# A change to a kernel

A Trainium2 kernel in raw Bass. Each change is traced through the code before it is run; then its result is given, and at the end why.

## The inputs

The reference program's inputs, by name, type and shape:

~~~text
x: float32 [6250, 256]
src: int32 [100000]
dst: int32 [100000]
edge_attr_64: float32 [100000, 64]
edge_weight: float32 [100000]
L0_gnn_weight: float32 [256, 256]
L0_gnn_attn_l: float32 [4, 64]
L0_gnn_attn_r: float32 [4, 64]
L1_gnn_W: float32 [256, 256]
L2_gnn_Wq: float32 [256, 256]
L2_gnn_bq: float32 [256]
L2_gnn_Wk: float32 [256, 256]
L2_gnn_bk: float32 [256]
L2_gnn_Wv: float32 [256, 256]
L2_gnn_bv: float32 [256]
L2_gnn_We: float32 [64, 32]
L2_gnn_be: float32 [32]
L2_gnn_Wo: float32 [256, 256]
L2_gnn_bo: float32 [256]
L2_gnn_ln1_g: float32 [256]
L2_gnn_ln1_b: float32 [256]
L2_gnn_ln2_g: float32 [256]
L2_gnn_ln2_b: float32 [256]
L2_gnn_W1: float32 [256, 1024]
L2_gnn_b1: float32 [1024]
L2_gnn_W2: float32 [1024, 256]
L2_gnn_b2: float32 [256]
L2_gnn_alpha: float32 [1]
L2_gnn_beta: float32 [1]
L3_gnn_W: float32 [256, 256]
L3_gnn_W_e: float32 [64, 256]
L3_gnn_att_src: float32 [8, 32]
L3_gnn_att_dst: float32 [8, 32]
L3_gnn_att_edge: float32 [8, 32]
L3_gnn_bias: float32 [256]
L3_gnn_gamma: float32 [256]
L3_gnn_beta: float32 [256]
~~~

## The kernel

This version passes the check below. Parts that the changes do not touch are left out, as marked.

~~~python
from contextlib import ExitStack
import numpy as np
import concourse.bass as bass
from concourse import mybir
P = 128
N, E, D, ED = 6250, 100000, 256, 64
NT = -(-N // P)
NPAD = NT * P
LAST_ROWS = N - (NT - 1) * P
ET = -(-E // P)
TAIL = E - (ET - 1) * P
UNROLL = 16
NS = -(-(ET + NT - 1) // UNROLL) * UNROLL
SB = -(-NS // P)
H, C = 8, D // 8
H0, C0 = 4, D // 4
C1 = C + 1
AW = H * C1
# ... lines 19 to 21 left out
G = P // H
# ... lines 23 to 38 left out
ds = bass.ds
class Kept:
    pass
def wait(eng, sem, value):
    if not isinstance(value, int) or value > 0:
        eng.wait_ge(sem, value)
def ticks(eng, total, unroll, lag, body, peel=1):
    groups = total // unroll
    for it in range(peel):
# ... lines 48 to 54 left out
def live(it, c, unroll, total):
    return not isinstance(it, int) or 0 <= it * unroll + c < total
# ... lines 57 to 60 left out
        self.eng, self.sem, self.n = eng, sem, 0
# ... lines 62 to 65 left out
def walk_tables(nc, k, src, dst, ew):
    with ExitStack() as c:
        sb = lambda name, shape, dt=F32: c.enter_context(nc.sbuf_tensor(name, shape, dt))
        sem = lambda name: c.enter_context(nc.semaphore(name))
# ... lines 70 to 89 left out
        before = sb("before", [P, NT])
# ... lines 91 to 333 left out
def globals_of(nc, c):
    sb = lambda name, shape, dt=F32: c.enter_context(nc.sbuf_tensor(name, shape, dt))
    c.enter_context(nc.allow_non_contiguous_dma(reason="a few small strided loads of indices and columns"))
    k = Kept()
    k.got = [c.enter_context(nc.semaphore(f"got{n}")) for n in range(8)]
# ... lines 339 to 345 left out
    k.iota = sb("iota", [P, P])
    k.iota_i = sb("iota_i", [P, P], I32)
    k.ones = sb("ones", [1, P])
    k.drel = sb("drel", [P, NS])
# ... lines 350 to 369 left out
def row_stats(nc, tag, k, x, kept=False):
    TG = 7
    rs, nb = (k.rs_x, k.nb_x) if kept else (k.rs, k.nb)
    with ExitStack() as c:
        sb = lambda name, shape, dt=F32: c.enter_context(nc.sbuf_tensor(f"{tag}_{name}", shape, dt))
        sem = lambda name: c.enter_context(nc.semaphore(f"{tag}_{name}"))
# ... lines 376 to 398 left out
def normalized(nc, tag, k, x, y, func, rs, nb, stats):
    with nc.semaphore(f"{tag}_norm") as s_norm, nc.Block() as block:
        @block.scalar
        def _(act):
            def body(it, u):
                t = it * 7 + u
                nc.scalar.activation(y[:, ds(t * D, D)], x[:, ds(t * D, D)], func, bias=nb[:, ds(t, 1)],
                                     scale=rs[:, ds(t, 1)]).then_inc(s_norm, 1)
# ... lines 407 to 416 left out
def project(nc, tag, k, x, func, outs):
    U = 4
# ... lines 419 to 421 left out
    with ExitStack() as c:
        sb = lambda name, shape, dt=F32: c.enter_context(nc.sbuf_tensor(f"{tag}_{name}", shape, dt))
        sem = lambda name: c.enter_context(nc.semaphore(f"{tag}_{name}"))
# ... lines 425 to 432 left out
        with nc.Block() as block:
            @block.scalar
            def _(act):
                def body(it, u):
                    t = it * U + u
                    if live(it, u, U, NT):
                        wait(act, s_t, t - 1)
                        nc.scalar.activation(z[:, u % 2, :], x[:, ds(t * D, D)], func, bias=k.nb[:, ds(t, 1)],
                                             scale=k.rs[:, ds(t, 1)]).then_inc(s_z, 1)
                    r = u - 2
                    if live(it, r, U, NT):
# ... lines 444 to 447 left out
                        for m, (w, b, width, col, st, target) in enumerate(outs):
                            scale = 1.0 if col is None else col[:, ds(s, 1)]
# ... lines 450 to 502 left out
def aggregate(nc, tag, k, table, weights):
    R, W, LAG = 8, 4, 2
    width = AW if weights else D
    with ExitStack() as c:
        sb = lambda name, shape, dt=F32: c.enter_context(nc.sbuf_tensor(f"{tag}_{name}", shape, dt))
        sem = lambda name: c.enter_context(nc.semaphore(f"{tag}_{name}"))
        idx = sb("ag_idx", [P, 2, UNROLL // 2], I32)
        got = sb("ag_got", [P, R, width])
        sel = sb("ag_sel", [P, W, P])
        wgt = sb("ag_wgt", [P, W, AW]) if weights else None
        cur = sb("ag_cur", [P, W, AW])
        pa = [c.enter_context(nc.psum_tensor(f"{tag}_ag_p{n}", [P, 512], F32)) for n in range(W)]
        s_idx, s_turn, s_got = sem("ag_si"), sem("ag_turn"), k.got
        s_rhs, s_mm, s_cur, s_acc, s_init = (sem("ag_rhs"), sem("ag_mm"), sem("ag_scur"), sem("ag_acc"),
                                             sem("ag_init"))
        s_used = s_rhs if weights else s_mm
        with nc.Block() as block:
# ... lines 520 to 564 left out
            def _(pe):
                def body(it, u):
# ... lines 567 to 572 left out
                    else:
                        pe.wait_ge(s_got[u % R], 16 * fills(it, u, UNROLL, R) + k.seen[u % R])
                        nc.tensor.matmul(pa[u % W][:, 0:D], sel[:, u % W, :], got[:, u % R, :],
                                         start=True, stop=True).then_inc(s_mm, 1)
                ticks(pe, NS, UNROLL, 0, body)
            @block.scalar
            def _(act):
                def body(it, u):
# ... lines 581 to 585 left out
                    act.wait_ge(s_cur, s + 1)
                    wait(act, s_acc, s)
                    nc.scalar.activation(k.acc[:, ds(act_j[0][u % 4] * AW, width)], cur[:, u % W, 0:width],
# ... lines 589 to 594 left out
def layer0_edges(nc, k, xr, src, dst, t0, al0):
    TG = 7
    W0 = D + H0
    with ExitStack() as c:
        sb = lambda name, shape, dt=F32: c.enter_context(nc.sbuf_tensor(name, shape, dt))
        sem = lambda name: c.enter_context(nc.semaphore(name))
# ... lines 601 to 604 left out
        lg = sb("l0_lg", [P, NT, H0])
# ... lines 606 to 609 left out
        s_ld, s_f, s_t, s_i = sem("l0_ld"), sem("l0_sf"), sem("l0_st"), sem("l0_si")
        s_got, s_ex, s_v, s_lg = k.got[0:NT // TG], sem("l0_ex"), sem("l0_v"), sem("l0_slg")
        with nc.Block() as block:
# ... lines 613 to 617 left out
            def _(pe):
                pe.wait_ge(s_f, 1)
# ... lines 620 to 630 left out
            def _(act):
                for g in range(NT // TG):
                    act.wait_ge(s_lg, g + 1)
                    ts = slice(g * TG, (g + 1) * TG)
                    nc.scalar.activation(lg[:, ts, :], lg[:, ts, :], ACT.Exp).then_inc(s_ex, 1)
            @block.vector
            def _(dve):
# ... lines 638 to 640 left out
                dve.sem_inc(s_f, 1)
# ... lines 642 to 644 left out
                bc = lambda a: a.unsqueeze(2).to_broadcast([P, TG, H0])
                for g in range(NT // TG):
                    ts = slice(g * TG, (g + 1) * TG)
                    lgg, mxg = lg[:, ts, :], mx[:, ts]
                    dve.wait_ge(s_got[g], k.seen[g] + 32 * TG)
                    v(nc.vector.tensor_tensor(lgg, al[:, ts, :], got[:, ts, D:W0], ALU.add))
                    v(nc.vector.scalar_tensor_tensor(out=lgg, in0=lgg, scalar=0.01, in1=lgg, op0=ALU.mult, op1=ALU.max))
                    v(nc.vector.tensor_reduce(mxg, lgg, AX.X, ALU.max))
                    v(nc.vector.tensor_tensor(lgg, lgg, bc(mxg), ALU.subtract))
                    dve.sem_inc(s_lg, 1)
                    dve.wait_ge(s_ex, g + 1)
                    v(nc.vector.tensor_reduce(mxg, lgg, AX.X, ALU.add))
                    v(nc.vector.reciprocal(mxg, mxg))
                    v(nc.vector.tensor_tensor(lgg, lgg, bc(mxg), ALU.mult))
                    rows = got[:, ts, 0:D].rearrange("p t (h d) -> p t h d", h=H0)
                    v(nc.vector.tensor_tensor(rows, rows, lgg.unsqueeze(3).to_broadcast([P, TG, H0, C0]), ALU.mult))
# ... lines 661 to 663 left out
                    v(nc.vector.tensor_tensor(xv, xv, tmp[:, :, :].unsqueeze(2).to_broadcast([P, TG, H0, C0]), ALU.add))
# ... lines 665 to 668 left out
def add_scaled(nc, k, xr):
    with nc.semaphore("as_v") as s_v, nc.Block() as block:
        @block.vector
        def _(dve):
            def body(it, u):
                t = it * 7 + u
                if live(it, u, 7, NT):
                    nc.vector.scalar_tensor_tensor(out=xr[:, ds(t * D, D)], in0=k.acc[:, ds(t * AW, D)],
                                                   scalar=k.dis[:, ds(t, 1)], in1=xr[:, ds(t * D, D)],
                                                   op0=ALU.mult, op1=ALU.add).then_inc(s_v, 1)
# ... lines 679 to 684 left out
def layer2_scores(nc, k, keys, queries, we, ef):
    R, W, EB = 8, 4, 4
    with ExitStack() as c:
        sb = lambda name, shape, dt=F32: c.enter_context(nc.sbuf_tensor(name, shape, dt))
        sem = lambda name: c.enter_context(nc.semaphore(name))
# ... lines 690 to 692 left out
        sel = sb("sc_sel", [P, W, P])
# ... lines 694 to 701 left out
        s_init, s_sel, s_tr, s_cp, s_q, s_key, s_prod, s_sc, s_ae = (
            sem("sc_init"), sem("sc_ssel"), sem("sc_str"), sem("sc_cp"), sem("sc_sq"), sem("sc_key"),
            sem("sc_sprod"), sem("sc_sc"), sem("sc_ae"))
        with nc.Block() as block:
# ... lines 706 to 723 left out
            def _(sp):
                base = [None]
                sp.wait_ge(s_init, 2)
                def body(it, u):
# ... lines 728 to 732 left out
                    wait(sp, s_tr, t - EB + 1)
# ... lines 734 to 736 left out
            def _(dve):
                heads = lambda a: a.rearrange("p (h c) -> p h c", h=H)
                def body(it, u):
                    t = it * UNROLL + u
                    if live(it, u, UNROLL, NS):
                        wait(dve, s_tr, t - W + 1)
                        nc.vector.tensor_scalar(sel[:, u % W, :], k.iota[:, :], k.drel[:, ds(t, 1)], None,
                                                ALU.is_equal).then_inc(s_sel, 1)
                    a = u - 3
                    if live(it, a, UNROLL, NS):
# ... lines 747 to 750 left out
                        nc.vector.tensor_tensor(
                            heads(prod[:, a % W, :]), heads(got[:, a % R, :]),
                            epr[:, a % W, :].unsqueeze(1).to_broadcast([P, H, C]), ALU.add).then_inc(s_key, 1)
                    b = u - 4
                    if live(it, b, UNROLL, NS):
                        s = it * UNROLL + b
                        dve.wait_ge(s_key, s + 1)
                        dve.wait_ge(s_q, s + 1)
                        nc.vector.tensor_tensor(prod[:, b % W, :], prod[:, b % W, :], pq[b % W][:, 0:D],
                                                ALU.mult).then_inc(s_prod, 1)
# ... lines 761 to 769 left out
            def _(pe):
                j = [None]
                def body(it, u):
                    t = it * UNROLL + u
                    if live(it, u, UNROLL, NS):
                        pe.wait_ge(s_sel, t + 1)
                        pe.wait_ge(s_ef[u % EB], 16 * fills(it, u, UNROLL, EB))
                        wait(pe, s_cp, t - 1)
                        nc.tensor.transpose(pt[u % 2][:, 0:P], sel[:, u % W, :], k.ident[:, :])
                        nc.tensor.transpose(pt[u % 2][:, P:2 * P], efr[:, u % EB, :], k.ident[:, :]).then_inc(s_tr, 1)
                    r = u - 1
                    if live(it, r, UNROLL, NS):
# ... lines 782 to 787 left out
                        pe.wait_ge(s_cp, s + 1)
# ... lines 789 to 792 left out
                        nc.tensor.matmul(pw[r % 2][:, 0:EW], tr[:, r % 2, P:2 * P], we, start=True,
                                         stop=True).then_inc(s_q, 1)
                ticks(pe, NS, UNROLL, 1, body)
            @block.scalar
            def _(act):
                def body(it, u):
                    t = it * UNROLL + u
                    if live(it, u, UNROLL, NS):
                        act.wait_ge(s_tr, t + 1)
                        wait(act, s_q, t - 1)
                        nc.scalar.activation(tr[:, u % 2, :], pt[u % 2][:, 0:2 * P], ACT.Copy).then_inc(s_cp, 1)
                    r = u - 2
                    if live(it, r, UNROLL, NS):
                        s = it * UNROLL + r
                        act.wait_ge(s_q, s + 1)
# ... lines 808 to 814 left out
def run_flags(nc, k):
    R, S = NS // CF, CF
    with ExitStack() as c:
        sb = lambda name, shape, dt=F32: c.enter_context(nc.sbuf_tensor(name, shape, dt))
        keys = [sb(f"rf_k{n}", [R, S, P]) for n in range(3)]
        flags = sb("rf_f", [R, S, RW])
        s_ld, s_v, s_st = (c.enter_context(nc.semaphore(n)) for n in ("rf_ld", "rf_v", "rf_st"))
        with nc.Block() as block:
            @block.vector
            def _(dve):
# ... lines 825 to 827 left out
                v(nc.vector.tensor_copy(k.hmask_t[:, :].rearrange("p (s h) -> p s h", h=H),
                                        k.ident[0:H, 0:H].unsqueeze(1).to_broadcast([H, G, H])))
# ... lines 830 to 833 left out
                v(nc.vector.tensor_scalar(own, own, -BIG, None, ALU.mult))
                v(nc.vector.tensor_scalar(later, later, -BIG, None, ALU.mult))
# ... lines 836 to 843 left out
                sp.wait_ge(s_v, 10)
                for h in range(H):
                    sp.dma_start(k.runs.ap().rearrange("(r s h) n -> r s h n", s=S, h=H)[:, :, h, :],
                                 flags[:, :, :]).then_inc(s_st, 16)
                sp.wait_ge(s_st, 16 * H)
def layer3_edges(nc, k, table, a_dst):
    U, LAG = 2 * G, 2
    FW = G * H
    half = 8
    with ExitStack() as c:
        sb = lambda name, shape, dt=F32: c.enter_context(nc.sbuf_tensor(name, shape, dt))
        sem = lambda name: c.enter_context(nc.semaphore(name))
# ... lines 856 to 861 stand in the diff
        lg = sb("le_lg", [P, FW])
        ex = sb("le_ex", [P, 2, FW])
        part = sb("le_part", [P, 2 * P])
        run = sb("le_run", [P, P])
        mx = sb("le_mx", [P, P])
        cols = sb("le_cols", [P, 4, G])
        heads = sb("le_heads", [H, 4, G])
        chain = sb("le_chain", [H, 2, 2, G + 1])
        ini = sb("le_ini", [P, 2, G])
        init = sb("le_init", [P, 2])
        rise = sb("le_rise", [H, 1])
        drop = sb("le_drop", [H, P])
        drop_row = sb("le_droprow", [1, H])
        fac_row = sb("le_facrow", [1, H])
        fac = sb("le_fac", [P, H])
        wgt = sb("le_wgt", [P, 2, AW])
        cur = sb("le_cur", [P, 4, AW])
        scaled = sb("le_scaled", [P, AW])
        ps = lambda name: c.enter_context(nc.psum_tensor(name, [P, 512], F32))
# ... lines 881 to 887 stand in the diff
        s_ld = [sem(f"le_ld{n}") for n in range(2)]
        STATS = ["add_src", "add_edge", "cols_f", "ones", "leaky", "mask", "scan", "scan_b", "cols", "heads", "carry",
                 "chain", "chain_b", "ini", "init", "run", "whole", "rise", "drop", "subtract", "fac_row", "fac"]
        MOVES = ["logits", "tails", "starts", "maxima", "drop", "factor"]
        stat = lambda b, name: b * len(STATS) + STATS.index(name) + 1
        move = lambda b, name: b * len(MOVES) + MOVES.index(name) + 1
        per_step = lambda a: a.rearrange("p (s h) -> p s h", h=H)
        rev = lambda a: a[:, ::-1]
        def group(it, u, tick, back):
            b, n = it * 2 + u // G - back, u // G - back
            if u % G != tick or not (not isinstance(it, int) or 0 <= b < NG):
                return None
            return b, n % 2, it + n // 2
        with nc.Block() as block:
            @block.sync
            def _(sp):
                def body(it, u):
                    if g := group(it, u, 0, 0):
                        b, par, pair = g
                        wait(sp, s_stat, stat(b - 2, "whole"))
                        sp.dma_start(ae[:, par, :], k.ae_dram.ap()[:, ds(b * FW, FW)]).then_inc(s_ld[par], 16)
                        sp.dma_start(flags[:, par, 0:RW], k.runs.ap()[ds(b * FW, FW), :]).then_inc(s_ld[par], 16)
# ... lines 910 to 913 left out
            def _(pool):
                def body(it, u):
                    t = it * U + u
                    if u % half == 0:
                        h = u // half
                        if u % G == 0:
                            wait(pool, s_stat, stat(it * 2 + u // G - 2, "add_src"))
# ... lines 921 to 929 left out
            def _(dve):
                for n in range(4):
                    nc.vector.memset(cur[:, n, :], 0.0)
                nc.vector.memset(chain[:, :, :, :], -BIG).then_inc(s_init, 1)
                dve.wait_ge(s_init, 1)
                def maxima(it, u, slot):
                    now = lambda tick, at, back=1: slot == at and group(it, u, tick, back)
                    own = lambda b, name: dve.wait_ge(s_stat, stat(b, name))
                    if g := now(6, 0):
                        b, par, pair = g
                        dve.wait_ge(s_got[par], pair * (16 * G) + (16 * G + k.seen[par]))
                        dve.wait_ge(s_q, b * 4 + 4)
                        wait(dve, s_ex, b)
                        last_cols = got[:, par * G:(par + 1) * G, :].rearrange("p s (h c) -> p s h c", h=H)[:, :, :, C]
                        nc.vector.tensor_tensor(per_step(lg[:, :]), last_cols, per_step(pq[:, 0:FW]),
                                                ALU.add).then_inc(s_stat, 1)
                    if g := now(6, 1):
                        b, par, pair = g
                        dve.wait_ge(s_ld[par], pair * 32 + 32)
                        own(b, "add_src")
                        nc.vector.tensor_tensor(lg[:, :], lg[:, :], ae[:, par, :], ALU.add).then_inc(s_stat, 1)
                        nc.vector.tensor_tensor(
                            cols[:, 0:2, :], flags[:, par, P + 1:RW].unsqueeze(2).to_broadcast([P, 2, G]),
                            k.smask[:, :].unsqueeze(1).to_broadcast([P, 2, G]), ALU.mult).then_inc(s_stat, 1)
                    if g := now(6, 2):
                        b, par, pair = g
                        last_cols = got[:, par * G:(par + 1) * G, :].rearrange("p s (h c) -> p s h c", h=H)[:, :, :, C]
                        nc.vector.memset(last_cols, 1.0).then_inc(s_stat, 1)
                        own(b, "add_edge")
                        nc.vector.scalar_tensor_tensor(out=lg[:, :], in0=lg[:, :], scalar=0.2, in1=lg[:, :],
                                                       op0=ALU.mult, op1=ALU.max).then_inc(s_stat, 1)
                    if g := now(7, 0):
                        b, par, pair = g
                        own(b, "leaky")
                        nc.vector.tensor_tensor(per_step(lg[:, :]), per_step(lg[:, :]),
                                                k.neg[:, ds(b * G, G)].unsqueeze(2).to_broadcast([P, G, H]),
                                                ALU.add).then_inc(s_stat, 1)
                    if g := now(8, 1):
                        b, par, pair = g
                        dve.wait_ge(s_pe, move(b, "logits"))
                        nc.vector.tensor_tensor_scan(part[:, 0:P], flags[:, par, 0:P], pb[:, 0:P], -BIG, ALU.add,
                                                     ALU.max).then_inc(s_stat, 1)
                    if g := now(8, 2):
                        b, par, pair = g
                        nc.vector.tensor_tensor_scan(rev(part[:, P:2 * P]), rev(flags[:, par, 1:P + 1]), rev(pb[:, 0:P]),
                                                     -BIG, ALU.add, ALU.max).then_inc(s_stat, 1)
                    if g := now(9, 0):
                        b, par, pair = g
                        own(b, "scan_b")
                        nc.vector.tensor_tensor(
                            cols[:, 2:4, :], part[:, P - 1:P + 1].unsqueeze(2).to_broadcast([P, 2, G]),
                            k.smask[:, :].unsqueeze(1).to_broadcast([P, 2, G]), ALU.mult).then_inc(s_stat, 1)
                    if g := now(10, 1):
                        b, par, pair = g
                        dve.wait_ge(s_pe, move(b, "tails"))
                        nc.vector.tensor_copy(heads[:, :, :], px[0:H, 0:4 * G].rearrange("p (a s) -> p a s", a=4)
                                              ).then_inc(s_stat, 1)
                        nc.vector.tensor_copy(chain[:, par, 0, 0:1], chain[:, 1 - par, 0, G:G + 1]).then_inc(s_stat, 1)
                    if g := now(10, 2):
                        b, par, pair = g
                        own(b, "carry")
                        nc.vector.tensor_tensor_scan(chain[:, par, 0, 1:G + 1], heads[:, 0, :], heads[:, 2, :],
                                                     chain[:, par, 0, 0:1], ALU.add, ALU.max).then_inc(s_stat, 1)
                        nc.vector.tensor_tensor_scan(rev(chain[:, par, 1, 0:G - 1]), rev(heads[:, 1, 1:G]),
                                                     rev(heads[:, 3, 1:G]), -BIG, ALU.add, ALU.max).then_inc(s_stat, 1)
                    if g := now(12, 0):
                        b, par, pair = g
                        dve.wait_ge(s_pe, move(b, "starts"))
                        nc.vector.tensor_tensor(
                            ini[:, :, :], px[:, 64:64 + 2 * G + 2].rearrange("p (a s) -> p a s", a=2)[:, :, 0:G],
                            k.smask[:, :].unsqueeze(1).to_broadcast([P, 2, G]), ALU.mult).then_inc(s_stat, 1)
                    if g := now(12, 1):
                        b, par, pair = g
                        own(b, "ini")
                        nc.vector.tensor_reduce(init[:, :], ini[:, :, :], AX.X, ALU.add).then_inc(s_stat, 1)
                    if g := now(12, 2):
                        b, par, pair = g
                        own(b, "init")
                        nc.vector.tensor_tensor_scan(run[:, :], flags[:, par, 0:P], pb[:, 0:P], init[:, 0:1], ALU.add,
                                                     ALU.max).then_inc(s_stat, 1)
                    if g := now(13, 0):
                        b, par, pair = g
                        own(b, "run")
                        nc.vector.tensor_tensor_scan(rev(mx[:, :]), rev(flags[:, par, 1:P + 1]), rev(run[:, :]),
                                                     init[:, 1:2], ALU.add, ALU.max).then_inc(s_stat, 1)
                    if g := now(13, 1):
                        b, par, pair = g
                        own(b, "whole")
                        nc.vector.tensor_tensor(rise[:, :], chain[:, par, 0, 0:1], mx[0:H, 0:1],
                                                ALU.subtract).then_inc(s_stat, 1)
                    if g := now(13, 2):
                        b, par, pair = g
                        own(b, "rise")
                        nc.vector.tensor_scalar_min(drop[:, :], rise[:, 0:1].to_broadcast([H, P]), 0.0
                                                    ).then_inc(s_stat, 1)
                    if g := now(15, 0):
                        b, par, pair = g
                        dve.wait_ge(s_pe, move(b, "maxima"))
                        nc.vector.tensor_tensor(lg[:, :], lg[:, :], pb[:, 0:FW], ALU.subtract).then_inc(s_stat, 1)
                    if g := now(15, 2):
# ... lines 1030 to 1040 stand in the diff
                        if u % G == 0:
                            dve.wait_ge(s_ex, it * 2 + u // G - 1)
                        wait(dve, s_mm, t - 1)
                        nc.vector.tensor_tensor(
                            wgt[:, u % 2, :].rearrange("p (h c) -> p h c", h=H),
                            got[:, u, :].rearrange("p (h c) -> p h c", h=H),
                            ex[:, u // G, (u % G) * H:(u % G + 1) * H].unsqueeze(2).to_broadcast([P, H, C1]),
                            ALU.mult).then_inc(s_rhs, 1)
                    maxima(it, u, 0)
                    r = a - LAG
                    if live(it, r, U, NS):
                        s = it * U + r
# ... lines 1053 to 1063 stand in the diff
                        wait(dve, s_acc, s - 3)
                        nc.vector.scalar_tensor_tensor(out=cur[:, r % 4, :], in0=before, scalar=k.same[:, ds(s, 1)],
# ... lines 1066 to 1077 stand in the diff
            def _(pe):
                pe_j = [None]
                def body(it, u):
                    a = u - U
                    if live(it, a, U, NS):
                        t = it * U + a
                        pe.wait_ge(s_rhs, t + 1)
                        wait(pe, s_cur, t - 3)
                        nc.tensor.matmul(pa[u % 4][:, 0:AW], sel[:, u, :], wgt[:, u % 2, :], start=True,
                                         stop=True).then_inc(s_mm, 1)
                    if g := group(it, u, 7, 1):
                        pe.wait_ge(s_stat, stat(g[0], "mask"))
                        nc.tensor.transpose(pb[:, 0:P], lg[:, :], k.ident[:, :]).then_inc(s_pe, 1)
                    if g := group(it, u, 9, 1):
                        pe.wait_ge(s_stat, stat(g[0], "cols"))
                        nc.tensor.matmul(px[0:H, 0:4 * G], k.hmask[:, :], cols[:, :, :].rearrange("p a s -> p (a s)"),
                                         start=True, stop=True).then_inc(s_pe, 1)
                    if g := group(it, u, 13, 1):
                        pe.wait_ge(s_stat, stat(g[0], "whole"))
                        nc.tensor.transpose(pb[:, 0:P], mx[:, :], k.ident[:, :]).then_inc(s_pe, 1)
                    n = u - 2
                    if live(it, n, U, NS):
                        pe.wait_ge(s_sel, it * U + n + 1)
                        if n % 4 == 0:
# ... lines 1102 to 1108 stand in the diff
                        if q % 4 == 0 or u == 0:
                            _, pe_j[0] = nc.values_load_multi_w_load_instructions(
                                k.step_j[0:1, ds(it * U + first, 4)], engines=(mybir.EngineType.PE,), min_val=0,
                                max_val=NT - 1,
                                skip_runtime_bounds_check_because="j(s) is clamped to the last node tile")
                        if q % 4 == 0:
                            pe.wait_ge(s_cp, f + 1)
                        if q % G == 0:
                            wait(pe, s_stat, stat(it * 2 + q // G - 1, "add_src"))
                        for m in (q % 4 * 2, q % 4 * 2 + 1):
                            o = (first + m) % G * H
                            for n in range(3):
# ... lines 1121 to 1123 left out
                        if q % 4 == 1:
                            last.then_inc(s_q, 1)
                    if g := group(it, u, 10, 1):
                        pe.wait_ge(s_stat, stat(g[0], "chain_b"))
                        nc.tensor.matmul(px[:, 64:64 + 2 * G + 2], k.hmask_t[:, :],
                                         chain[:, g[1], :, :].rearrange("p a s -> p (a s)"), start=True,
                                         stop=True).then_inc(s_pe, 1)
                    if g := group(it, u, 13, 1):
                        pe.wait_ge(s_stat, stat(g[0], "drop"))
                        nc.tensor.matmul(px[:, 160:160 + H], drop[:, :], k.ident[0:H, 0:H], start=True,
                                         stop=True).then_inc(s_pe, 1)
                    if g := group(it, u, 15, 1):
                        pe.wait_ge(s_stat, stat(g[0], "fac_row"))
                        nc.tensor.matmul(px[:, 192:192 + H], sel[0:1, g[1] * G, :], fac_row[:, :], start=True,
                                         stop=True).then_inc(s_pe, 1)
                ticks(pe, NS, U, U, body, 2)
            @block.scalar
# ... lines 1141 to 1152 stand in the diff
                        if r % 4 == 0 or u == 0:
                            _, act_j[0] = nc.values_load_multi_w_load_instructions(
                                k.step_j[0:1, ds(s - r % 4, 4)], engines=(mybir.EngineType.Activation,), min_val=0,
                                max_val=NT - 1,
                                skip_runtime_bounds_check_because="j(s) is clamped to the last node tile")
                        act.wait_ge(s_cur, s + 1)
# ... lines 1159 to 1174 stand in the diff
        k.seen[n] += 16 * G * (NG // 2)
def segment_softmax(nc, tag, k):
    NB4 = CB // 4
    with ExitStack() as c:
        sb = lambda name, shape, dt=F32: c.enter_context(nc.sbuf_tensor(f"{tag}_{name}", shape, dt))
        sem = lambda name: c.enter_context(nc.semaphore(f"{tag}_{name}"))
        seq, run = k.acc[:, 0:SEQ], k.acc[:, SEQ:2 * SEQ]
        kraw = k.acc[:, 0:SEQ + 2]
        new = sb("sm_new", [P, SEQ + 1])
        per = sb("sm_per", [P, CB * P])
        tail = sb("sm_tail", [P, 2])
# ... lines 1186 to 1191 left out
        s_key, s_v, s_per, s_t, s_seq, s_max, s_b, s_sub, s_ex = (
# ... lines 1193 to 1197 left out
        perh = lambda a: a.rearrange("p (c b) -> p c b", c=CH).unsqueeze(3).to_broadcast([P, CH, CB, H])
        edge4 = bch(k.edge[:, :])
        with nc.Block() as block:
            @block.sync
            def _(sp):
                for ch in range(CH):
                    sp.dma_start(kraw[ch * H:(ch + 1) * H, :],
                                 k.keys.ap()[P - 1 + ch * SEQ:P + 1 + (ch + 1) * SEQ]
                                 .rearrange("(a n) -> a n", a=1).to_broadcast([H, SEQ + 2])).then_inc(s_key, 16)
# ... lines 1207 to 1221 left out
            def _(dve):
                v = Chain(dve, s_v)
                v(nc.vector.tensor_tensor(perm, edge4, perh(k.weight[:, :]), ALU.mult))
# ... lines 1225 to 1228 left out
                v(nc.vector.tensor_scalar(new[:, :], new[:, :], -BIG, None, ALU.mult))
# ... lines 1230 to 1254 left out
                for g in range(NB4):
                    dve.wait_ge(s_b, g + 1)
                    nc.vector.tensor_tensor(per[:, g * 512:(g + 1) * 512], per[:, g * 512:(g + 1) * 512], pt[g % 4][:, :],
                                            ALU.subtract).then_inc(s_sub, 1)
# ... lines 1259 to 1275 left out
            def _(act):
# ... lines 1277 to 1280 left out
                for g in range(NB4):
                    act.wait_ge(s_sub, g + 1)
                    nc.scalar.activation(edge4[:, :, g * 4:(g + 1) * 4, :],
                                         per[:, g * 512:(g + 1) * 512].rearrange("p (b c h) -> p c b h", c=CH, h=H),
                                         ACT.Exp).then_inc(s_ex, 1)
                act.wait_ge(s_ex, NB4)
# ... lines 1287 to 1309 left out
def spread(a, rows=P):
    return a.rearrange("(a n) -> a n", a=1).to_broadcast([rows, a.shape[0]])
def column(a):
    return a.rearrange("(k p) -> p k", p=P)
def fold_gain(nc, k, name, w, width, gain, shift, bias, cols):
    with ExitStack() as c:
        sem = lambda n: c.enter_context(nc.semaphore(name + n))
        pb = [c.enter_context(nc.psum_tensor(f"{name}p{n}", [P, 512], F32)) for n in range(2)]
        s_mm, s_v = sem("mm"), sem("v")
        with nc.Block() as block:
            @block.tensor
            def _(pe):
# ... lines 1322 to 1330 left out
                last.then_inc(s_mm, 1)
            @block.vector
            def _(dve):
                v = Chain(dve, s_v)
                dve.wait_ge(s_mm, 1)
                if cols:
                    v(nc.vector.tensor_tensor(bias, bias, pb[0][:, 0:width // P], ALU.add))
                else:
                    v(nc.vector.tensor_tensor(bias, bias, pb[0][0:1, 0:width], ALU.add))
                for n in range(KT):
                    v(nc.vector.tensor_scalar(w[:, n, :], w[:, n, :], gain[:, n:n + 1], None, ALU.mult))
def attention_output(nc, k, y, wo, bo, alpha, rd):
    U = 4
    with ExitStack() as c:
        sb = lambda name, shape, dt=F32: c.enter_context(nc.sbuf_tensor(name, shape, dt))
        sem = lambda name: c.enter_context(nc.semaphore(name))
# ... lines 1347 to 1351 left out
        with nc.Block() as block:
            @block.vector
            def _(dve):
                def body(it, u):
                    t = it * U + u
                    if live(it, u, U, NT):
                        wait(dve, s_t, t - 1)
                        nc.vector.tensor_tensor(
                            a[:, u % 2, :].rearrange("p (h c) -> p h c", h=H),
                            k.acc[:, ds(t * AW, AW)].rearrange("p (h c) -> p h c", h=H)[:, :, 0:C],
                            rd[:, ds(t * H, H)].unsqueeze(2).to_broadcast([P, H, C]), ALU.mult).then_inc(s_a, 1)
                    r = u - 2
                    if live(it, r, U, NT):
                        s = it * U + r
                        dve.wait_ge(s_o, s + 1)
                        nc.vector.scalar_tensor_tensor(out=y[:, ds(s * D, D)], in0=po[r % 2][:, 0:D], scalar=alpha,
                                                       in1=y[:, ds(s * D, D)], op0=ALU.mult, op1=ALU.add).then_inc(s_y, 1)
# ... lines 1369 to 1403 left out
def feed_forward(nc, k, y, xr, wf1, bf1, wf2, bf2, beta):
    U = 4
    with ExitStack() as c:
        sb = lambda name, shape, dt=F32: c.enter_context(nc.sbuf_tensor(name, shape, dt))
        sem = lambda name: c.enter_context(nc.semaphore(name))
# ... lines 1409 to 1416 left out
        with nc.Block() as block:
            @block.scalar
            def _(act):
                def body(it, u):
                    t = it * U + u
                    if live(it, u, U, NT):
                        wait(act, s_t, t - 1)
                        nc.scalar.activation(z[:, u % 2, :], y[:, ds(t * D, D)], ACT.Identity, bias=k.nb[:, ds(t, 1)],
                                             scale=k.rs[:, ds(t, 1)]).then_inc(s_z, 1)
                    r = u - 2
                    if live(it, r, U, NT):
# ... lines 1428 to 1430 left out
                        for f in range(FT):
                            last = nc.scalar.activation(g[:, r % 2, f * P:(f + 1) * P],
                                                        ph[r % 2][f // 4][:, (f % 4) * P:(f % 4 + 1) * P], ACT.Gelu,
                                                        bias=bf1[:, f:f + 1])
# ... lines 1435 to 1437 left out
            def _(dve):
                def body(it, u):
# ... lines 1440 to 1445 left out
                    if live(it, r, U, NT):
                        s = it * U + r
                        dve.wait_ge(s_o, s + 1)
                        nc.vector.scalar_tensor_tensor(out=y[:, ds(s * D, D)], in0=po[r % 2][:, 0:D], scalar=beta,
                                                       in1=y[:, ds(s * D, D)], op0=ALU.mult, op1=ALU.add).then_inc(s_y, 1)
# ... lines 1451 to 1488 left out
def layer3_rows(nc, k, xr, y, rd, bias):
    U = 7
    with ExitStack() as c:
        a = c.enter_context(nc.sbuf_tensor("l3_a", [P, U, D], F32))
        s_n, s_b, s_a, s_y = (c.enter_context(nc.semaphore(n)) for n in ("l3_sn", "l3_sb", "l3_sa", "l3_sy"))
        with nc.Block() as block:
            @block.scalar
            def _(act):
                def body(it, u):
                    t = it * U + u
                    nc.scalar.activation(y[:, ds(t * D, D)], xr[:, ds(t * D, D)], ACT.Relu, bias=k.nb[:, ds(t, 1)],
                                         scale=k.rs[:, ds(t, 1)]).then_inc(s_n, 1)
# ... lines 1501 to 1530 left out
def final_output(nc, k, xr, y, gamma, beta, out):
    U = 8
    with ExitStack() as c:
        z = c.enter_context(nc.sbuf_tensor("fo_z", [P, U, D], F32))
        sem = lambda n: c.enter_context(nc.semaphore(n))
        s_z, s_b, s_1, s_2, s_out = sem("fo_z_"), sem("fo_b"), sem("fo_1"), sem("fo_2"), [sem(f"fo_out{n}") for n in range(U)]
        with nc.Block() as block:
            @block.scalar
            def _(act):
                def body(it, u):
                    t = it * U + u
                    wait(act, s_out[u], it * 16)
                    nc.scalar.activation(z[:, u, :], y[:, ds(t * D, D)], ACT.Identity, bias=k.nb[:, ds(t, 1)],
                                         scale=k.rs[:, ds(t, 1)]).then_inc(s_z, 1)
# ... lines 1545 to 1577 left out
def split3(nc, a, parts, n):
    with nc.semaphore("split3") as s_v, nc.Block() as block:
# ... lines 1580 to 1586 left out
def denominators(nc, tag, k, rd):
    with nc.semaphore(f"{tag}_dn") as s_v, nc.Block() as block:
# ... lines 1589 to 1595 left out
def fold_attention(nc, name, tmp, jobs):
    with nc.semaphore(name) as s_v, nc.Block() as block:
# ... lines 1598 to 1772 left out
~~~

## The check

Each version is built for the chip and then run in the instruction-level simulator with its race detector on. The run must end, and the outputs must be finite and agree with the reference within bounds. A version can fail by a data race, a semaphore race, a deadlock, NaN or inf, wrong values, a read of memory that it has not written, or a refusal by the build. The simulator fills memory that was never written with NaN and refuses most reads of bytes that still belong to an earlier tile.

## Change 1, to the kernel above

~~~diff
--- before.py
+++ after.py
@@ -856,6 +856,7 @@
         idx = sb("le_idx", [P, U // half, half], I32)
         got = sb("le_got", [P, U, AW])
         sel = sb("le_sel", [P, U, P])
+        dist = sb("le_dist", [P, 2, P])
         tr = sb("le_tr", [P, 2, 4 * P], BF16)
         ae = sb("le_ae", [P, 2, FW])
         flags = sb("le_flags", [P, 2, RW])
@@ -881,7 +882,7 @@
         pa = [ps(f"le_pa{n}") for n in range(4)]
         pt, pq, pb, px = ps("le_pt"), ps("le_pq"), ps("le_pb"), ps("le_px")
         s_idx, s_turn, s_got = sem("le_sidx"), sem("le_turn"), k.got[0:2]
-        s_sel, s_tr, s_cp, s_q = sem("le_ssel"), sem("le_str"), sem("le_scp"), sem("le_sq")
+        s_dist, s_sel, s_tr, s_cp, s_q = sem("le_dist_"), sem("le_ssel"), sem("le_str"), sem("le_scp"), sem("le_sq")
         s_stat, s_pe, s_ex, s_f = sem("le_stat"), sem("le_spe"), sem("le_sex"), sem("le_sf")
         s_rhs, s_mm, s_cur, s_acc, s_init = sem("le_rhs"), sem("le_mm"), sem("le_scur"), sem("le_acc"), sem("le_sinit")
         s_scaled = sem("le_sscaled")
@@ -1030,11 +1031,19 @@
                         b, par, pair = g
                         dve.wait_ge(s_f, b + 1)
                         nc.vector.tensor_scalar(fac_row[:, :], drop_row[:, :], 1.0, None, ALU.subtract).then_inc(s_stat, 1)
-                    if g := now(1, 0, 2):
+                    if g := now(1, 2, 2):
                         b, par, pair = g
                         dve.wait_ge(s_pe, move(b, "factor"))
                         nc.vector.tensor_scalar(fac[:, :], px[:, 192:192 + H], 1.0, None, ALU.add).then_inc(s_stat, 1)
                 def body(it, u):
+                    r = u - U - LAG
+                    if r % G == 0 and live(it, r, U, NS):
+                        wait(dve, s_cur, it * U + r)
+                        dve.wait_ge(s_stat, stat(it * 2 + r // G, "fac"))
+                        nc.vector.tensor_tensor(
+                            scaled[:, :].rearrange("p (h c) -> p h c", h=H),
+                            cur[:, (r - 1) % 4, :].rearrange("p (h c) -> p h c", h=H),
+                            fac[:, :].unsqueeze(2).to_broadcast([P, H, C1]), ALU.mult).then_inc(s_scaled, 1)
                     a = u - U
                     if live(it, a, U, NS):
                         t = it * U + a
@@ -1053,11 +1062,6 @@
                         before = cur[:, (r - 1) % 4, :]
                         wait(dve, s_cur, s)
                         if r % G == 0:
-                            dve.wait_ge(s_stat, stat(it * 2 + r // G, "fac"))
-                            nc.vector.tensor_tensor(
-                                scaled[:, :].rearrange("p (h c) -> p h c", h=H),
-                                before.rearrange("p (h c) -> p h c", h=H),
-                                fac[:, :].unsqueeze(2).to_broadcast([P, H, C1]), ALU.mult).then_inc(s_scaled, 1)
                             dve.wait_ge(s_scaled, it * 2 + r // G + 1)
                             before = scaled[:, :]
                         dve.wait_ge(s_mm, s + 1)
@@ -1066,12 +1070,6 @@
                                                        in1=pa[r % 4][:, 0:AW], op0=ALU.mult,
                                                        op1=ALU.add).then_inc(s_cur, 1)
                     maxima(it, u, 1)
-                    n = u - 2
-                    if live(it, n, U, NS):
-                        s = it * U + n
-                        wait(dve, s_mm, s - U + 1)
-                        nc.vector.tensor_scalar(sel[:, n % U, :], k.iota[:, :], k.drel[:, ds(s, 1)], None,
-                                                ALU.is_equal).then_inc(s_sel, 1)
                     maxima(it, u, 2)
                 ticks(dve, NS, U, U + LAG, body, 2)
             @block.tensor
@@ -1102,7 +1100,7 @@
                             wait(pe, s_cp, it * 8 + n // 4)
                         nc.tensor.transpose(pt[:, (n % 4) * P:(n % 4 + 1) * P], sel[:, n % U, :],
                                             k.ident[:, :]).then_inc(s_tr, 1)
-                    q = u - 6
+                    q = u - 7
                     if q % 4 < 2 and live(it, q - q % 4, U, NS):
                         first = q - q % 4
                         f = it * 8 + first // 4
@@ -1141,12 +1139,35 @@
             def _(act):
                 act_j = [None]
                 def body(it, u):
-                    e = u - 5
+                    if g := group(it, u, 14, 1):
+                        b, par, pair = g
+                        act.wait_ge(s_pe, move(b, "drop"))
+                        wait(act, s_stat, stat(b - 1, "fac_row"))
+                        nc.scalar.activation(drop_row[:, :], px[0:1, 160:160 + H], ACT.Exp).then_inc(s_f, 1)
+                    if g := group(it, u, 15, 1):
+                        b, par, pair = g
+                        act.wait_ge(s_stat, stat(b, "subtract"))
+                        wait(act, s_mm, b * G - G)
+                        nc.scalar.activation(ex[:, par, :], lg[:, :], ACT.Exp).then_inc(s_ex, 1)
+                    n = u - 1
+                    if live(it, n, U, NS):
+                        m = it * U + n
+                        wait(act, s_sel, m - 1)
+                        nc.scalar.activation(dist[:, n % 2, :], k.iota[:, :], ACT.Abs, bias=k.drel[:, ds(m, 1)],
+                                             scale=-1.0).then_inc(s_dist, 1)
+                    e = u - 6
                     if e % 4 == 0 and live(it, e, U, NS):
                         f = it * 8 + e // 4
                         act.wait_ge(s_tr, f * 4 + 4)
                         wait(act, s_q, f - 1)
                         nc.scalar.activation(tr[:, (e // 4) % 2, :], pt[:, :], ACT.Copy).then_inc(s_cp, 1)
+                    n = u - 2
+                    if live(it, n, U, NS):
+                        m = it * U + n
+                        act.wait_ge(s_dist, m + 1)
+                        wait(act, s_mm, m - U + 1)
+                        nc.scalar.activation(sel[:, n % U, :], dist[:, n % 2, :], ACT.Relu, bias=1.0,
+                                             scale=-1.0).then_inc(s_sel, 1)
                     r = u - U - LAG
                     if live(it, r, U, NS):
                         s = it * U + r
@@ -1159,16 +1180,6 @@
                         wait(act, s_acc, s)
                         nc.scalar.activation(k.acc[:, ds(act_j[0][r % 4] * AW, AW)], cur[:, r % 4, :],
                                              ACT.Copy).then_inc(s_acc, 1)
-                    if g := group(it, u, 14, 1):
-                        b, par, pair = g
-                        act.wait_ge(s_pe, move(b, "drop"))
-                        wait(act, s_stat, stat(b - 1, "fac_row"))
-                        nc.scalar.activation(drop_row[:, :], px[0:1, 160:160 + H], ACT.Exp).then_inc(s_f, 1)
-                    if g := group(it, u, 15, 1):
-                        b, par, pair = g
-                        act.wait_ge(s_stat, stat(b, "subtract"))
-                        wait(act, s_mm, b * G - G)
-                        nc.scalar.activation(ex[:, par, :], lg[:, :], ACT.Exp).then_inc(s_ex, 1)
                 ticks(act, NS, U, U + LAG, body, 2)
                 act.wait_ge(s_acc, NS)
     for n in range(2):
~~~

### Trace

1. Hunks in order.
   - Adds `dist` [P, 2, P], 1024 bytes per partition, and `s_dist`.
   - Moves the `fac` step from slot 0 to slot 2 of tick 1.
   - Moves the `scaled` product to the head of the DVE body; its old place keeps only the `s_scaled` wait.
   - Removes the DVE `is_equal` that wrote `sel`.
   - Moves the PE's `pq` matmuls from `q = u - 6` to `q = u - 7`.
   - On ACT: `drop_row` and `ex` move to the head, `Abs` into `dist` and `Relu` into `sel` are new, and the `pt` copy moves from `u - 5` to `u - 6`.

2. Constants. G = 16, U = 32, LAG = 2. ET = 782 and NT = 49 give 830, rounded to NS = 832 = 26 × 32. NG = 52 by the group width.

3. Is the new `sel` value equal to the old one? `dist = |drel - iota|`, then `relu(1 - dist)`. Equal integers give 0, then 1. Integers that differ give at least 1, then 0. The Trainium skill (ScalarE: Activation LUTs) gives abs and relu a 1 ULP budget and says they sit in every table set, so they can run beside Exp. The lines that fill `drel` are left out. A finite out-of-range marker gives 0. The form `bias=k.drel[:, ds(m, 1)]` is a legal [P, 1] operand. `bias=1.0` is an immediate; the skill permits immediates for scale and bias.

4. `dist` ring. Body u writes step m = it·32 + u - 1, then `sel` for step it·32 + u - 2. Slots are `n % 2` in both, and U is even, so step m keeps its parity: step 31 is written at u = 0 of the next trip with n = -1, slot 1, and read at u = 1 with n = -1, slot 1. Read after write is closed by `act.wait_ge(s_dist, m + 1)`. For overwrite, `wait(act, s_sel, m - 1)` requires steps 0 to m-2 done, and step m-2 was the slot's last reader. At m = 2 the value is 1, already issued in body u = 2. No self-block follows.

5. `sel` ring. The writer waits `s_mm >= m - 31`. For m = 32 this is 1: matmul 0, which read slot 0. The transpose of step 0 came earlier on PE. A further reader is `sel[0:1, g[1] * G, :]`, the factor product. At u = 31 of trip it it reads slot 0, just before matmul 32·it at u = 0 of the next trip. Slot 0 is rewritten after `s_mm >= 32·it + 1`. At u = 15 it reads slot 16, and slot 16 is rewritten at u = 18 after the matmul of PE body 16. TensorE matmuls complete in program order, as the Trainium skill (TensorE: Matmul & The Clock Gate) states, so both reads are over. PE sees each `sel` through `pe.wait_ge(s_sel, ...)` before the transpose, and the later matmul on PE inherits it.

6. The removed DVE block carried a wait on `s_mm` and the only `s_sel` increments. All `s_sel` increments now come from ACT, in order. DVE's remaining waits `wait(dve, s_mm, t - 1)` and `dve.wait_ge(s_mm, s + 1)` are stronger than the lost one.

7. `pt` and `tr`. The copy for e = 0 is now at u = 6 and waits `s_tr >= 4`: PE transpose 3, body u = 5, which needs `sel` 3 from ACT body 5. PE at u = 6, n = 4 waits `s_cp >= 1`, supplied by ACT body 6 before its own `sel` step. In body 6 the copy's predecessor is `dist` 5, which waits `s_sel >= 4`, from ACT body 5. For trip it, u = 2: PE waits `s_cp >= 8·it`; the copy f = 8·it - 1 has e = -4 at ACT u = 2 and needs transpose 32·it - 1 from PE u = 1. `tr` reuse waits `s_q >= f - 1`, satisfied by the second half of f-2 at PE body u = e, six bodies earlier.

8. Does `q = u - 7` break at the trip edge? At u = 31, q = 24 loads `pe_j` for first = 24 and does m = 0, 1. At u = 0, q = -7, `q % 4` = 1, first = -8. The `u == 0` branch, dormant before, reloads `ds(it * U - 8, 4)`, the same four steps. f = 8·it - 2 matches the old 8(it-1) + 6. Column o: (-8 + 2) % 16 = 10 and (24 + 2) % 16 = 10. For it = 0, `live` rejects -8; for it = 26, 824 < 832 is live. The operand lines of those matmuls are left out.

9. `pq`. A group's last half, q = 13 or 29, falls on PE tick 4 of the next group. DVE's `add_src` at tick 6 waits `s_q >= 4b + 4`, so it has two ticks of room. PE's next first write at u = 7 waits `add_src` of 2·it - 1, issued at DVE u = 6. The bank is never shared in time.

10. `fac`. At u = 1, slot 2, b = 2·it - 2; at u = 17, b = 2·it - 1. `scaled` at u = 2 asks for `stat(2·it - 2, "fac")`, at u = 18 for 2·it - 1. Both were issued one body earlier. `fac` stays last in `STATS`, since the next group's `add_src` comes at tick 6, so the count keeps its meaning. The later read of `px` ends before PE's write at tick 9, which waits for `cols`, a later stat.

11. `scaled`. Its read of `cur` needs the previous step: `wait(dve, s_cur, it * U + r)`. At it = 1, u = 2, r = -32 the value is 0, the wait is skipped, and the memset is covered by `s_init`. That same count covers the last reader of the old `scaled`, sixteen steps back. The consumer still waits `s_scaled >= it * 2 + r // G + 1`, 1 on the first use.

12. Can the moved ACT heads deadlock? ACT 14 needs PE 13's `drop` product, which needs DVE (13, 2) and `sel` from ACT 13. ACT 15 needs `subtract`, DVE (15, 0), which needs `maxima` from PE 13 and matmuls up to PE 13. DVE's `fac_row` (15, 2) needs `s_f` from ACT 14. DVE's `cur` in bodies 14 and 15 needs `s_acc` only for accumulations three steps back. DVE u = 16 needs `ex` from ACT 15. Every edge points to an earlier point. `ex` overwrite: at u = 31 it needs `s_mm >= 32·it - 16`, reached at PE 15. `drop_row` and `lg` keep their guards, `fac_row` of b-1 and `wait(dve, s_ex, b)`.

13. Space. 1 KiB is added; the whole total cannot be formed from the printed lines.

14. Weighing. No ordering or value fault was found. The riskiest new access is the ACT write of `sel` across engines, closed by `wait(act, s_mm, m - U + 1)`, and the newly live `u == 0` reload holds in its printed indices. Residual doubt lies in space, unseen operand lines and padding of `drel`. The forecast is a pass.

Verdict before the run: it passes the check (chance of passing: 83 in 100).

### Result

The version passed the check.

## Why change 1 passed

A near version deadlocked:

~~~text
DeadlockException: Deadlock detected!
simulate(): machine quiescent with 21 timeline(s) still parked — deadlock:
  core 0 I-11225: parked on SemWait { wait: SyncWait { sync_type: semaphore, id: 150, ant_name: Some("le_stat"), wait_mode: sem_ge_imm, wait_value: Some(17), wait_reg: None }, receive_overhead_ns: 0 }
  core 0 I-11416: parked on SemWait { wait: SyncWait { sync_type: semaphore, id: 150, ant_name: Some("le_stat"), wait_mode: sem_ge_imm, wait_value: Some(1), wait_reg: None }, receive_overhead_ns: 35 }
[cut]
~~~

From that version to this one:

~~~diff
--- before.py
+++ after.py
@@ -1101,5 +1101,5 @@
                         nc.tensor.transpose(pt[:, (n % 4) * P:(n % 4 + 1) * P], sel[:, n % U, :],
                                             k.ident[:, :]).then_inc(s_tr, 1)
-                    q = u - 6
+                    q = u - 7
                     if q % 4 < 2 and live(it, q - q % 4, U, NS):
                         first = q - q % 4
@@ -1156,5 +1156,5 @@
                         nc.scalar.activation(dist[:, n % 2, :], k.iota[:, :], ACT.Abs, bias=k.drel[:, ds(m, 1)],
                                              scale=-1.0).then_inc(s_dist, 1)
-                    e = u - 5
+                    e = u - 6
                     if e % 4 == 0 and live(it, e, U, NS):
                         f = it * 8 + e // 4
~~~

The risk is a cycle between ACT and PE. ACT now writes `sel` and also copies `pt`, and the copy comes before the `sel` write within a body.

With `e = u - 6`, the first copy stands in ACT body 6. It waits `s_tr >= 4`. PE's transpose 3 supplies that and needs `s_sel >= 4`, given by `sel` 3 in ACT body 5 (`n = u - 2`). The wait is met by an earlier body.

The near version had `e = u - 5`. Its copy stood in ACT body 5, ahead of `sel` 3 in the same body. ACT waits for transpose 3, PE waits for `sel` 3, and that `sel` lies behind ACT's wait. In the kernel before the change `u - 5` was safe because DVE wrote `sel`.

The printed parks are downstream: `le_stat` 1 is group 0's `add_src` and 17 is its `whole`. No statistic of group 0 had arrived, since `add_src` needs `s_q >= 4`, which needs `s_cp`. The ACT and PE parks are cut, so the message does not name that pair, but the printed code alone fixes the cycle. Moving `q` to `u - 7` puts the `pe.wait_ge(s_cp, f + 1)` of the `pq` matmuls one body after the copy (the transpose wait on `s_cp` stays at `n = u - 2`, body 6); by the printed waits `u - 6` would close too (not run). The rule comes from the code: an in-order queue cannot wait for its own later instruction.

On a chip. No chip run of this version is shown, and a pass in the simulator leaves that open.

The trace in hindsight. The forecast was right, and step 7 decided it: transpose 3 needs `sel` 3 "from ACT body 5", before the copy in body 6.

Step 6 is false in "are stronger than the lost one". In DVE body u the lost wait was `s - U + 1` = 32·it + u - 33, and both `t - 1` and the later `s + 1` give the same 32·it + u - 33. They are equal, which still suffices.

Step 12 is false in "three steps back": `wait(dve, s_acc, s - 3)` covers accumulations up to s - 4, four back. The order found there still stands.

Steps 3, 8 and 13 left doubts over unseen lines: the filling of `drel`, the `pq` operands and the space. The pass settles the first two for the simulator and this input only.

To carry over. When a producer moves to an engine that also consumes results derived from it through another engine, check the order of the two inside one body: the consumer's wait must be met by a production issued earlier on that queue.
